# A change to a kernel

A Trainium2 kernel in raw Bass. Each change is traced through the code before it is run; then its result is given, and at the end why.

## The inputs

From the reference program:

~~~python
kernel_name = 'mk_lm_tower_d2_tok_ids1024_r4_1f61da'
~~~

The reference program's inputs, by name, type and shape:

~~~text
x: int32 [8, 256]
L0_tok_head_weight_proj: float32 [256, 256]
L0_tok_head_weight: float32 [256, 5002]
L0_tok_tail_weight_proj_0: float32 [256, 64]
L0_tok_tail_weight_0: float32 [64, 15000]
L0_tok_tail_weight_proj_1: float32 [256, 16]
L0_tok_tail_weight_1: float32 [16, 30000]
L0_attn_Wq: float32 [4, 256, 256]
L0_attn_bq: float32 [4, 256]
L0_attn_Wk: float32 [4, 256, 256]
L0_attn_bk: float32 [4, 256]
L0_attn_Wv: float32 [4, 256, 256]
L0_attn_bv: float32 [4, 256]
L0_attn_Wo: float32 [4, 256, 256]
L0_attn_bo: float32 [4, 256]
L0_attn_ln1_s: float32 [4, 256]
L0_attn_ln1_b: float32 [4, 256]
L0_attn_W1: float32 [4, 256, 1024]
L0_attn_b1: float32 [4, 1024]
L0_attn_W2: float32 [4, 1024, 256]
L0_attn_b2: float32 [4, 256]
L0_attn_ln2_s: float32 [4, 256]
L0_attn_ln2_b: float32 [4, 256]
L0_ffn_Ws1: float32 [256, 128]
L0_ffn_Ws2: float32 [128, 256]
L0_ffn_W1: float32 [8, 256, 128]
L0_ffn_W2: float32 [8, 128, 256]
L0_ffn_Wr: float32 [256, 8]
L1_attn_Wq: float32 [16, 16, 16]
L1_attn_Wp: float32 [256, 256]
L1_attn_bp: float32 [256]
L1_ffn_gate_weight: float32 [64, 256]
L1_ffn_e_bias: float32 [64]
L1_ffn_w1: float32 [64, 128, 256]
L1_ffn_w2: float32 [64, 256, 128]
L1_ffn_w3: float32 [64, 128, 256]
L1_ffn_shared_gate: float32 [256, 256]
L1_ffn_shared_up: float32 [256, 256]
L1_ffn_shared_down: float32 [256, 256]
~~~

## The kernel

This version passes the check below. Parts that the changes do not touch are left out, as marked.

~~~python
import numpy as np
import concourse.bass as bass
from concourse import mybir
from contextlib import ExitStack
F32 = mybir.dt.float32
BF16 = mybir.dt.bfloat16
I32 = mybir.dt.int32
U32 = mybir.dt.uint32
ALU = mybir.AluOpType
ACT = mybir.ActivationFunctionType
AX = mybir.AxisListType
P = 128
T = 2048
D = 256
KD = D // P
NT = T // P
CH = 512
NC = T // CH
TPC = CH // P
# ... lines 20 to 36 left out
    def link(self, ins):
        self.n += 1
        ins.then_inc(self.sem, 1)
        self.eng.wait_ge(self.sem, self.base + self.n)
def make_identity(nc, ident, made, eng):
    eng.memset(ident[:, :], 0.0).then_inc(made, 1)
    eng.wait_ge(made, 1)
    eng.affine_select(out=ident[:, :], in_=ident[:, :], compare_op=ALU.not_equal, fill=1.0,
                      base=0, pattern=[[-1, P]], channel_multiplier=1).then_inc(made, 1)
    eng.wait_ge(made, 2)
def normalise(dve, chain, src, stats, mv, veps, eps, veps_ready, rstd_ready, rstd_count, rstd, dst, carrier):
    n = src.shape[1]
    for j in range(n):
        last = dve.bn_stats(stats[:, j, :], src[:, j, :])
    chain.link(last)
    dve.memset(carrier[:, :], 0.0)
    for j in range(n):
        last = dve.bn_aggr(mv[:, j, :], stats[:, j, :])
    chain.link(last)
    dve.tensor_scalar(veps[:, 0:n], mv[:, 0:n, 1], eps, None, ALU.add).then_inc(veps_ready, 1)
    dve.wait_ge(rstd_ready, rstd_count)
    for j in range(n):
        last = dve.tensor_scalar(dst[:, j, :], src[:, j, :], mv[:, j, 0:1], rstd[:, j:j + 1],
                                 ALU.subtract, ALU.mult)
    return last
def embed_phase(nc, ctx0, g, a):
    ctx = ExitStack()
    with nc.cleanup_on_exit(), ctx:
        def sb(name, shape, dt=F32):
            return ctx.enter_context(nc.sbuf_tensor(name, shape, dt))
        def pb(name, shape, dt=F32):
            return ctx.enter_context(nc.psum_tensor(name, shape, dt))
# ... lines 69 to 75 left out
        stats = sb("e_stats", [P, TPC, 6])
        mv = sb("e_mv", [P, TPC, 2])
        veps = sb("e_veps", [P, TPC])
        rstd = sb("e_rstd", [P, TPC])
        mhalf = sb("e_mhalf", [P, TPC])
        xn = sb("e_xn", [P, TPC, D])
# ... lines 82 to 94 left out
        s_ve = sem("e_veps_ready")
        s_rs = sem("e_rstd_ready")
        s_xn = sem("e_xn_ready")
# ... lines 98 to 103 left out
        ident, h, XT = g["ident"], g["h"], g["XT"]
# ... lines 105 to 113 left out
        def _(pool):
            make_identity(nc, ident, s_id, pool)
            pool.memset(g["ones"][:, :], 1.0)
            pool.memset(mhalf[:, :], -0.5).then_inc(s_mh, 1)
            pool.wait_ge(s_idx, 1)
            pool.wait_ge(s_mh, 1)
            def norm(c):
                pool.wait_ge(s_ve, c + 1)
                pool.tensor_tensor(rstd[:, :], veps[:, :], mhalf[:, :], ALU.pow).then_inc(s_rs, 1)
            for c in range(NC):
# ... lines 124 to 132 left out
                if c:
                    norm(c - 1)
            norm(NC - 1)
        @block.vector
        def _(dve):
            chain = Chain(dve, s_dve)
            dve.memset(rows[:, 0:TPC, :], 0.0).then_inc(s_zero, 1)
            dve.wait_ge(s_ids, 16)
            for i in range(3):
                last = dve.tensor_scalar(idx[:, i, :], ids[:, :], float(-CUTS[i]), None, ALU.add)
            last.then_inc(s_idx, 1)
            dve.memset(rows[:, TPC:, :], 0.0).then_inc(s_zero, 1)
            for c in range(NC):
# ... lines 146 to 148 left out
                hc = h[:, c * TPC:(c + 1) * TPC, :]
                normalise(dve, chain, hc, stats, mv, veps, 1e-5, s_ve, s_rs, c + 1, rstd, xn, g["carrier"]).then_inc(s_xn, 1)
        @block.tensor
        def _(pe):
            pe.wait_ge(s_id, 2)
            def rows_transposed(t):
# ... lines 155 to 158 left out
                for k in range(3):
                    w = P if k < 2 else EW - 2 * P
                    last = pe.transpose(pT[t % 2][0:w, k * P:(k + 1) * P], rows[:, t, k * P:k * P + w], ident[:, :])
                last.then_inc(s_t, 1)
            def xn_transposed(c):
                pe.wait_ge(s_xn, c + 1)
                if c:
                    pe.wait_ge(s_xc, c)
                to_columns(pe, pX, xn, ident).then_inc(s_xt, 1)
            rows_transposed(0)
            for t in range(NT):
# ... lines 170 to 179 left out
                if t % TPC == LATE and t > TPC:
                    xn_transposed(t // TPC - 1)
            xn_transposed(NC - 1)
        @block.scalar
        def _(act):
            def xT_copied(c):
                act.wait_ge(s_xt, c + 1)
                for k in range(KD):
                    last = act.activation(XT[:, k, c * CH:(c + 1) * CH], pX[k][:, :], ACT.Copy)
                last.then_inc(s_xc, 1)
            for t in range(NT + 1):
                if t < NT:
                    act.wait_ge(s_t, t + 1)
                    if t >= 2:
                        act.wait_ge(s_y, t - 1)
                    act.activation(rowsT[:, t % 2, 0:2, :], pT[t % 2][:, 0:2 * P].rearrange("p (k q) -> p k q", k=2), ACT.Copy)
                    w = EW - 2 * P
                    act.activation(rowsT[0:w, t % 2, 2, :], pT[t % 2][0:w, 2 * P:3 * P], ACT.Copy).then_inc(s_tc, 1)
                if t:
                    act.wait_ge(s_y, t)
                    act.activation(h[:, t - 1, :], pY[(t - 1) % 2][:, 0:D], ACT.Copy, scale=SCALE_EMB).then_inc(s_h, 1)
# ... lines 201 to 206 stand in the diff
STEPS_BEFORE, LOOPS = 2, (ITEMS - 4) // NC
def products_before(s):
    return 0 if s == 0 else 4 * KD + PER_STEP * (s - 1)
def steps(eng, body):
    for s in range(STEPS_BEFORE):
        body(s, 0)
    with eng.Fori(0, LOOPS) as l:
        for s in range(STEPS_BEFORE, STEPS_BEFORE + NC):
            body(s, l)
    for s in range(STEPS_BEFORE + NC * LOOPS, ITEMS + 2):
        body(s, 0)
def blocks_phase(nc, ctx0, g, a):
    ctx = ExitStack()
    with nc.cleanup_on_exit(), ctx:
        def sb(name, shape, dt=F32):
            return ctx.enter_context(nc.sbuf_tensor(name, shape, dt))
        def pb(name, shape, dt=F32):
            return ctx.enter_context(nc.psum_tensor(name, shape, dt))
        def sem(name):
            return nc.alloc_semaphore(name)
        ident, XT = g["ident"], g["XT"]
# ... lines 228 to 254 left out
        xn = [sb(f"b_xn{i}", [P, TPC, D]) for i in range(2)]
        stats = sb("b_stats", [P, TPC, 6])
        mv = sb("b_mv", [P, TPC, 2])
        veps = sb("b_veps", [P, TPC])
        rstd = sb("b_rstd", [P, TPC])
        mhalf = sb("b_mhalf", [P, TPC])
        nil = sb("b_nil", [P, D])
        ring = [pb(f"b_ring{i}", [P, CH]) for i in range(RING)]
        pN = pb("b_pN", [P, TPC, D])
# ... lines 264 to 279 left out
        s_n = sem("b_rows_natural")
        s_nf = sem("b_pN_free")
        s_ve = sem("b_veps_ready")
        s_rs = sem("b_rstd_ready")
# ... lines 284 to 323 left out
        def _(pe):
            def body(s, l):
# ... lines 326 to 340 left out
                def qkv(j, tiles=range(KD)):
                    c = s % NC
                    for m in tiles:
                        product(KD, lambda k: wqkv[:, j, k, m * P:(m + 1) * P], lambda k: XT[:, k, c * CH:(c + 1) * CH])
                def to_rows(src, n):
                    if n:
                        pe.wait_ge(s_nf, 2 * NC * l + n)
                    for j in range(TPC):
                        for k in range(KD):
                            last = pe.transpose(pN[:, j, k * P:(k + 1) * P], src[:, k, j * P:(j + 1) * P], ident[:, :])
                    last.then_inc(s_n, 1)
                def to_columns(src, done):
                    for j in range(TPC):
                        for k in range(KD):
                            last = pe.transpose(pR[k][:, j * P:(j + 1) * P], src[:, j, k * P:(k + 1) * P], ident[:, :])
# ... lines 356 to 365 left out
                if ln1(s):
                    pe.wait_ge(s_s1, NC * l + s)
                    to_rows(s1, n)
# ... lines 369 to 371 left out
                if ln2(s):
                    pe.wait_ge(s_s2, NC * l + s - 1)
                    to_rows(s2, n)
                if s < ITEMS:
                    qkv(2, range(0, KD - 1))
                if ln1(s):
# ... lines 378 to 380 left out
                    to_columns(xn[0], s_r1)
# ... lines 382 to 390 left out
                if ln2(s):
                    pe.wait_ge(s_xn2, NC * l + s - 1)
                    pe.wait_ge(s_x1, min(ITEMS, s) + NC * l)
                    to_columns(xn[1], s_r2)
# ... lines 395 to 408 left out
        def _(act):
# ... lines 410 to 412 left out
            def body(s, l):
# ... lines 414 to 473 left out
                if ln2(s):
                    act.wait_ge(s_r2, NC * l + s - 1)
                    c = (s - 2) % NC
                    for m in range(KD):
                        last = act.activation(XT[:, m, c * CH:(c + 1) * CH], pR[m][:, :], ACT.Identity,
# ... lines 479 to 492 left out
        def _(pool):
            pool.memset(mhalf[:, :], -0.5).then_inc(s_mh, 1)
# ... lines 495 to 497 left out
            with pool.Fori(0, ITEMS) as i:
                for j in range(2):
                    pool.wait_ge(s_ve, 2 * i + j + 1)
                    pool.tensor_tensor(rstd[:, :], veps[:, :], mhalf[:, :], ALU.pow).then_inc(s_rs, 1)
# ... lines 502 to 505 left out
        def _(dve):
# ... lines 507 to 509 left out
            def body(s, l):
                chain = Chain(dve, s_dve, chain_at(s, l))
                n = norms_before(s)
                if ln1(s):
                    dve.wait_ge(s_a, NC * l + s)
                    c = (s - 1) % NC
                    dve.tensor_tensor(s1[:, :, :], a2[:, :, :], XT[:, :, c * CH:(c + 1) * CH], ALU.add).then_inc(s_s1, 1)
                if ln2(s):
                    dve.wait_ge(s_ff, KD * (NC * l + s - 1))
                    c = (s - 2) % NC
                    dve.tensor_tensor(s2[:, :, :], ffo[:, :, :], X1T[:, :, c * CH:(c + 1) * CH], ALU.add).then_inc(s_s2, 1)
                if ln1(s):
                    n += 1
                    dve.wait_ge(s_n, 2 * NC * l + n)
                    last = normalise(dve, chain, pN, stats, mv, veps, 1e-6, s_ve, s_rs, 2 * NC * l + n, rstd, xn[0], g["carrier"])
# ... lines 525 to 527 left out
                if ln2(s):
                    n += 1
                    dve.wait_ge(s_n, 2 * NC * l + n)
                    last = normalise(dve, chain, pN, stats, mv, veps, 1e-6, s_ve, s_rs, 2 * NC * l + n, rstd, xn[1], g["carrier"])
# ... lines 532 to 534 left out
                if s < ITEMS:
                    dve.wait_ge(s_qkv, NC * l + s + 1)
                    chain.link(dve.tensor_scalar(em1[:, :, :, :], eqk[:, :, :, :], -1.0, None, ALU.add))
                    for m in range(KD):
                        for b in range(2):
                            o = slice(b * SEQ, (b + 1) * SEQ)
                            last = dve.scalar_tensor_tensor(K[:, m, o], em1[:, 1, m, o], 1.0, rqk[:, 1, m, o],
                                                            ALU.add, ALU.add, accum_out=ksum[:, 2 * m + b:2 * m + b + 1])
                    last = dve.scalar_tensor_tensor(Q[:, :, :], em1[:, 0, :, :], 1.0, rqk[:, 0, :, :], ALU.add, ALU.add)
                    chain.link(last)
                    for m in range(KD):
                        for b in range(2):
                            o = slice(b * SEQ, (b + 1) * SEQ)
                            dve.scalar_tensor_tensor(g["junk"][:, 2 * m + b, :], K[:, m, o], 1.0, vv[:, m, o], ALU.mult, ALU.mult,
                                                     accum_out=kv[:, 2 * m + b:2 * m + b + 1])
                            last = dve.tensor_scalar(den[:, m, o], Q[:, m, o], ksum[:, 2 * m + b:2 * m + b + 1], 1e-6,
                                                     ALU.mult, ALU.add)
                    chain.link(last)
                    chain.link(dve.reciprocal(rec[:, :, :], den[:, :, :]))
                    for m in range(KD):
                        for b in range(2):
                            o = slice(b * SEQ, (b + 1) * SEQ)
                            last = dve.scalar_tensor_tensor(mix[:, m, o], Q[:, m, o], kv[:, 2 * m + b:2 * m + b + 1],
                                                            rec[:, m, o], ALU.mult, ALU.mult)
                    last.then_inc(s_mix, 1)
                    chain.n += 1
                    dve.sem_inc(s_dve, 1)
                want = 2 * ln1(s) + 2 * ln2(s) + 5 * (s < ITEMS)
                assert chain.n == want, (s, chain.n, want)
            steps(dve, body)
def to_rows(pe, out, src, col, ident):
    for j in range(TPC):
        for k in range(KD):
            last = pe.transpose(out[:, j, k * P:(k + 1) * P], src[:, k, col + j * P:col + (j + 1) * P], ident[:, :])
    return last
def to_columns(pe, out, src, ident):
    for j in range(TPC):
        for k in range(KD):
            last = pe.transpose(out[k][:, j * P:(j + 1) * P], src[:, j, k * P:(k + 1) * P], ident[:, :])
    return last
EXPERTS0 = 8
def shared0_phase(nc, ctx0, g, a):
    ctx = ExitStack()
    with ctx:
        def sb(name, shape, dt=F32):
            return ctx.enter_context(nc.sbuf_tensor(name, shape, dt))
        def pb(name, shape, dt=F32):
            return ctx.enter_context(nc.psum_tensor(name, shape, dt))
        def sem(name):
            return ctx.enter_context(nc.semaphore(name))
        ident, h, XT, prob = g["ident"], g["h"], g["XT"], g["prob"]
# ... lines 586 to 596 stand in the diff
        top = sb("f_top", [P, TPC, 8])
        gap = sb("f_gap", [P, TPC])
        egap = sb("f_egap", [P, TPC])
        tot = sb("f_tot", [P, TPC])
        rw = sb("f_rw", [P, TPC])
        whole = sb("f_whole", [P, TPC])
        most = sb("f_most", [P, 1])
        pN = pb("f_pN", [P, TPC, D])
        pR = [pb(f"f_pR{i}", [P, CH]) for i in range(KD)]
        pL = pb("f_pL", [P, 512])
        pH = pb("f_pH", [P, CH])
# ... lines 608 to 610 left out
        s_n = sem("f_rows_natural")
        s_nr = sem("f_rows_added")
        s_ve = sem("f_veps_ready")
        s_rs = sem("f_rstd_ready")
        s_xn = sem("f_xn_ready")
        s_r = sem("f_xn_transposed")
# ... lines 617 to 619 left out
        s_sq = sem("f_square_ready")
# ... lines 621 to 624 left out
        s_d = sem("f_down_done")
        s_ha = sem("f_h_added")
        s_dve = sem("f_dve_steps")
        s_mo = sem("f_most_ready")
        s_c = sem("f_count_done")
        block = ctx.enter_context(nc.Block())
        @block.sync
        def _(sp):
            sp.dma_start(ws1[:, :, :], a["ws1"].rearrange("(k p) n -> p k n", p=P)).then_inc(s_w, 16)
            sp.dma_start(ws2[:, :], a["ws2"]).then_inc(s_w, 16)
# ... lines 635 to 649 stand in the diff
                if c:
                    pe.wait_ge(s_re, c)
                for k in range(KD):
                    last = pe.matmul(pH[:, :], ws1[:, k, :], XT[:, k, c * CH:(c + 1) * CH], start=(k == 0), stop=(k == KD - 1))
                last.then_inc(s_h1, 1)
                if c:
                    pe.wait_ge(s_lr, c)
                for j in range(TPC):
                    for k in range(KD):
# ... lines 659 to 664 stand in the diff
                for j in range(TPC):
                    last = pe.matmul(pD[:, j, :], act2[:, j * P:(j + 1) * P], ws2[:, :], start=True, stop=True)
                last.then_inc(s_d, 1)
            pe.wait_ge(s_mo, 1)
# ... lines 669 to 690 stand in the diff
            for c in range(NC):
                hc = h[:, c * TPC:(c + 1) * TPC, :]
# ... lines 693 to 701 stand in the diff
                for j in range(TPC):
                    last = dve.max(top[:, j, :], pL[:, j * EXPERTS0:(j + 1) * EXPERTS0])
                chain.link(last)
                dve.tensor_tensor(gap[:, :], top[:, :, 1], top[:, :, 0], ALU.subtract).then_inc(s_gap, 1)
                dve.wait_ge(s_eg, c + 1)
                chain.link(dve.tensor_scalar(tot[:, :], egap[:, :], 1.0, None, ALU.add))
                chain.link(dve.reciprocal(rw[:, :], tot[:, :]))
                chain.link(dve.tensor_scalar(whole[:, :], rw[:, :], 1.0, None, ALU.is_ge))
                for j in range(TPC):
                    last = dve.tensor_scalar(prob[:, c * TPC + j, :], pL[:, j * EXPERTS0:(j + 1) * EXPERTS0],
                                             top[:, j, 0:1], whole[:, j:j + 1], ALU.is_equal, ALU.mult)
                last.then_inc(s_lr, 1)
                dve.wait_ge(s_d, c + 1)
                dve.tensor_tensor(hc, hc, pD[:, :, :], ALU.add).then_inc(s_ha, 1)
            dve.wait_ge(s_lr, NC)
            dve.tensor_reduce(most[:, :], prob[:, :, :], AX.XY, ALU.max).then_inc(s_mo, 1)
            dve.wait_ge(s_c, 1)
# ... lines 719 to 721 left out
def routed0_phase(nc, ctx0, g, a):
    ctx = ExitStack()
    with ctx:
        def sb(name, shape, dt=F32):
            return ctx.enter_context(nc.sbuf_tensor(name, shape, dt))
        def sem(name):
            return ctx.enter_context(nc.semaphore(name))
        h, XT, prob, flag = g["h"], g["XT"], g["prob"], g["routed"]
# ... lines 730 to 739 left out
        s_sq = sem("r_square_ready")
# ... lines 741 to 754 left out
        def _(pe):
            any_routed = pe.value_load(flag[0:1, 0:1], min_val=0, max_val=P)
            with pe.If(any_routed > 0):
                pe.sem_inc(s_d, 1)
                with pe.Fori(0, EXPERTS0) as e:
                    pe.wait_ge(s_w, 32 * e + 32)
                    for c in range(NC):
                        for k in range(KD):
                            last = pe.matmul(pH[:, :], w1[:, k, :], XT[:, k, c * CH:(c + 1) * CH], start=(k == 0), stop=(k == KD - 1))
                        last.then_inc(s_h1, 1)
                        pe.wait_ge(s_sq, NC * e + c + 1)
# ... lines 766 to 780 left out
        def _(dve):
            any_routed = dve.value_load(flag[0:1, 0:1], min_val=0, max_val=P)
            with dve.If(any_routed > 0):
                dve.sem_inc(s_ha, 1)
                with dve.Fori(0, EXPERTS0) as e:
                    dve.tensor_copy(pe_col[:, :], prob[:, :, bass.ds(e, 1)]).then_inc(s_pr, 1)
                    dve.wait_ge(s_pr, e + 1)
                    for c in range(NC):
                        dve.wait_ge(s_re, NC * e + c + 1)
                        dve.tensor_tensor(act2[:, :], relu[:, :], relu[:, :], ALU.mult).then_inc(s_sq, 1)
                        dve.wait_ge(s_d, NC * e + c + 2)
                        for j in range(TPC):
                            t = c * TPC + j
                            last = dve.scalar_tensor_tensor(h[:, t, :], pD[:, j, :], pe_col[:, t:t + 1], h[:, t, :],
                                                            ALU.mult, ALU.add)
# ... lines 796 to 805 left out
HW = P // QUAD
PACKS = 3
def queries_phase(nc, ctx0, g, a):
    ctx = ExitStack()
    with ctx:
        def sb(name, shape, dt=F32):
            return ctx.enter_context(nc.sbuf_tensor(name, shape, dt))
        def pb(name, shape, dt=F32):
            return ctx.enter_context(nc.psum_tensor(name, shape, dt))
        def sem(name):
# ... lines 816 to 826 stand in the diff
        rest = sb("q_rest", [P, KD, CH])
        pR = [pb(f"q_pR{i}", [P, CH]) for i in range(KD)]
        pQ = [pb(f"q_pQ{i}", [P, CH]) for i in range(KD)]
        pN = [pb(f"q_pN{i}", [P, 2, D]) for i in range(2)]
        s_z = sem("q_weights_zeroed")
        s_w = sem("q_weights_loaded")
        s_c = sem("q_constants_made")
        s_dve = sem("q_dve_steps")
        s_ve = sem("q_veps_ready")
        s_rs = sem("q_rstd_ready")
        s_xn = sem("q_xn_ready")
        s_r = sem("q_xn_transposed")
        s_x = sem("q_xT_ready")
        s_q = sem("q_projected")
        s_n = sem("q_rows_projected")
# ... lines 842 to 852 left out
                p0 = hd % 8 * DH
                sp.dma_start(wq[p0:p0 + DH, hd // 8, p0:p0 + DH], a["wq1"][hd]).then_inc(s_w, 16)
            for c in range(NC):
                sp.wait_ge(s_p3, c + 1)
                for i in range(SPLIT):
                    sp.dma_start(g["qparts"][i].rearrange("(k p) t -> p k t", p=P)[:, :, c * CH:(c + 1) * CH],
                                 part[:, c % 2, i, :, :]).then_inc(s_st[c % 2], 16)
            for i in range(2):
                sp.wait_ge(s_st[i], 16 * SPLIT * NC // 2)
        @block.gpsimd
# ... lines 863 to 886 stand in the diff
                for k in range(KD):
                    last = pe.matmul(pQ[k][:, :], wq[:, k, :], xT[:, c % 2, k, :], start=True, stop=True)
                last.then_inc(s_q, 1)
                if c:
                    pe.wait_ge(s_ne, c)
                for j in range(TPC):
                    for k in range(KD):
# ... lines 894 to 906 stand in the diff
                for k in range(KD):
                    last = act.activation(part[:, c % 2, 0, k, :], pQ[k][:, :], ACT.Copy)
# ... lines 909 to 929 stand in the diff
                for k in range(KD):
                    last = dve.tensor_tensor(rest[:, k, :], pQ[k][:, :], part[:, c % 2, 0, k, :], ALU.subtract)
                last.then_inc(s_r1, 1)
                dve.wait_ge(s_n, c + 1)
                for i in range(2):
                    last = dve.tensor_copy(qn[:, c * TPC + 2 * i:c * TPC + 2 * i + 2, :, :],
                                           pN[i][:, :, :].rearrange("p a (h d) -> p a h d", d=DH))
                last.then_inc(s_ne, 1)
                dve.wait_ge(s_p2, c + 1)
                dve.wait_ge(s_r1, c + 1)
                dve.tensor_tensor(part[:, c % 2, 2, :, :], rest[:, :, :], part[:, c % 2, 1, :, :], ALU.subtract).then_inc(s_p3, 1)
            dve.wait_ge(s_ne, NC)
def attention_phase(nc, ctx0, g, a):
    ctx = ExitStack()
    with ctx:
        def sb(name, shape, dt=F32):
            return ctx.enter_context(nc.sbuf_tensor(name, shape, dt))
        def pb(name, shape, dt=F32):
            return ctx.enter_context(nc.psum_tensor(name, shape, dt))
        def sem(name):
            return ctx.enter_context(nc.semaphore(name))
        ident, h, qn, sel = g["ident"], g["h"], g["qn"], g["sel"]
# ... lines 952 to 981 left out
        s_nr = sem("a_max_parts_ready")
# ... lines 983 to 989 left out
        s_r = sem("a_quad_transposed")
# ... lines 991 to 1028 left out
        def _(pe):
# ... lines 1030 to 1041 left out
            def maxima_transposed(i, l):
                pe.wait_ge(s_nr, 3 * (PACKS * l + i) + 3)
# ... lines 1044 to 1069 left out
            def quad_transposed(i, l, k):
# ... lines 1071 to 1073 left out
                for nt in range(NTS):
                    last = pe.transpose(pR[:, nt, :], OT[:, k % 2, nt * P:(nt + 1) * P], ident[:, :])
                last.then_inc(s_r, 1)
            def y_transposed(i, l):
                pe.wait_ge(s_y, QUADS * (PACKS * l + i + 1) + 1)
                pe.wait_ge(s_nte, min(i + 2, SEQS) if isinstance(l, int) else PACKS * l + i + 2)
                for nt in range(NTS):
                    for k in range(KD):
                        last = pe.transpose(pC[:, k, nt * P:(nt + 1) * P], y[:, nt, k * P:(k + 1) * P], ident[:, :])
# ... lines 1083 to 1120 left out
        def _(act):
# ... lines 1122 to 1127 left out
            def quad_copied(i, l, k):
                n = QUADS * (PACKS * l + i) + k
                act.wait_ge(s_o, QUAD * (n + 1) + 4)
                act.wait_ge(s_r, n + 1)
# ... lines 1132 to 1154 left out
        def _(dve):
# ... lines 1156 to 1158 left out
            def split(i, l):
# ... lines 1160 to 1163 left out
                dve.tensor_copy(npart[:, :, 0:HEADS], nmax[:, :, :]).then_inc(s_nr, 1)
                dve.wait_ge(s_nr, 3 * n + 1)
                dve.tensor_tensor(nrest[:, :, :], nmax[:, :, :], npart[:, :, 0:HEADS], ALU.subtract).then_inc(s_sp, 1)
                dve.wait_ge(s_sp, n + 1)
                dve.tensor_copy(npart[:, :, HEADS:2 * HEADS], nrest[:, :, :]).then_inc(s_nr, 1)
                dve.wait_ge(s_nr, 3 * n + 2)
                dve.tensor_tensor(npart[:, :, 2 * HEADS:SPLIT * HEADS], nrest[:, :, :], npart[:, :, HEADS:2 * HEADS], ALU.subtract)\
                    .then_inc(s_nr, 1)
            def divide(i, l, k):
                n = QUADS * (PACKS * l + i) + k
                quad = pR[:, :, :].rearrange("p t (g c) -> p t g c", c=HW)
                dve.wait_ge(s_r, n + 3)
# ... lines 1176 to 1179 left out
                dve.tensor_tensor(y[:, :, k * QUAD * DH:(k + 1) * QUAD * DH].rearrange("p t (g d) -> p t g d", d=DH),
                                  quad[:, :, :, 0:DH], rrec[:, k, :, :].unsqueeze(3).to_broadcast([P, NTS, QUAD, DH]), ALU.mult)\
                    .then_inc(s_y, 1)
            def add(i, l):
# ... lines 1184 to 1186 left out
                dve.tensor_tensor(rows, rows, pH[:, :, :], ALU.add).then_inc(s_h, 1)
            def body(i, l):
                for hd in range(HEADS):
# ... lines 1190 to 1199 left out
                    if i and hd == 9:
                        add(i - 1, l)
            dve.wait_ge(s_one, 4)
            dve.sem_inc(s_y, 1)
            for i in range(2):
                dve.sem_inc(s_r, 1)
# ... lines 1206 to 1212 left out
            add(SEQS - 1, 0)
# ... lines 1214 to 1228 left out
def router_phase(nc, ctx0, g, a):
    ctx = ExitStack()
    with ctx:
        def sb(name, shape, dt=F32):
            return ctx.enter_context(nc.sbuf_tensor(name, shape, dt))
        def pb(name, shape, dt=F32):
            return ctx.enter_context(nc.psum_tensor(name, shape, dt))
        def sem(name):
            return ctx.enter_context(nc.semaphore(name))
        ident, h, idx, ones_b, before = (g[n] for n in ("ident", "h", "idx", "ones_b", "before"))
# ... lines 1239 to 1243 left out
        hc = sb("m_hc", [P, TPC, D])
        stats = sb("m_stats", [P, NT, 6])
        mv = sb("m_mv", [P, NT, 2])
        veps = sb("m_veps", [P, NT])
        rstd = sb("m_rstd", [P, NT])
        mhalf = sb("m_mhalf", [P, NT])
        mvc = sb("m_mvc", [P, TPC, 2])
        rstdc = sb("m_rstdc", [P, TPC])
        xn = sb("m_xn", [P, TPC, D])
# ... lines 1253 to 1302 left out
        s_c = sem("m_constants_made")
        s_cc = sem("m_constants_cast")
        s_dve = sem("m_dve_steps")
        s_ve = sem("m_veps_ready")
        s_rs = sem("m_rstd_ready")
        s_xn = sem("m_xn_ready")
        s_xd = sem("m_rows_stored")
        s_r = sem("m_xn_transposed")
# ... lines 1311 to 1334 left out
        def _(sp):
# ... lines 1336 to 1343 left out
            with sp.Fori(0, NC) as l:
                sp.wait_ge(s_xn, l + 1)
                sp.dma_start(g["xrows"][bass.ds(l * CH, CH), :].rearrange("(j p) d -> p j d", p=P), xn[:, :, :]).then_inc(s_xd, 16)
# ... lines 1347 to 1349 left out
        def _(pool):
            pool.memset(zeros[:, :], 0.0).then_inc(s_z, 1)
            pool.memset(mhalf[:, :], -0.5).then_inc(s_c, 1)
            pool.memset(ones_b[:, :], 1.0).then_inc(s_c, 1)
            pool.memset(before[:, :], 1.0).then_inc(s_c, 1)
            pool.memset(lower[:, :, :], 1.0).then_inc(s_c, 1)
            pool.wait_ge(s_c, 4)
            pool.affine_select(out=before[:, :], in_=before[:, :], compare_op=ALU.is_gt, fill=0.0, base=0,
                               pattern=[[1, P]], channel_multiplier=-1).then_inc(s_c, 1)
            pool.affine_select(out=lower[:, :, :], in_=lower[:, :, :], compare_op=ALU.is_gt, fill=0.0, base=0,
                               pattern=[[1, NG], [-1, NG]], channel_multiplier=0).then_inc(s_c, 1)
            pool.iota(first_i[:, :], [[CAP, NEXP]], base=1, channel_multiplier=0).then_inc(s_c, 1)
            pool.iota(tok_i[:, :], [[P, NT]], base=0, channel_multiplier=1).then_inc(s_c, 1)
            pool.wait_ge(s_zd, 16)
            pool.wait_ge(s_cc, 2)
            pool.wait_ge(s_ve, 1)
            pool.tensor_tensor(rstd[:, :], veps[:, :], mhalf[:, :], ALU.pow).then_inc(s_rs, 1)
# ... lines 1367 to 1385 left out
        def _(pe):
            pe.wait_ge(s_c, 8)
            pe.wait_ge(s_w, 80)
            def logits(l, opening):
                pe.wait_ge(s_xn, l + 1)
                if not opening:
                    pe.wait_ge(s_h, l - 1 + 1)
                to_columns(pe, pR, xn, ident).then_inc(s_r, 1)
# ... lines 1394 to 1429 left out
        def _(act):
            def scores(l, opening):
                act.wait_ge(s_r, l + 1)
# ... lines 1433 to 1448 left out
        def _(dve):
            dve.wait_ge(s_c, 8)
# ... lines 1451 to 1457 left out
            PRE = 2
            chain = Chain(dve, s_dve)
            for t in range(NT):
                last = dve.bn_stats(stats[:, t, :], h[:, t, :])
            chain.link(last)
            for t in range(NT):
                last = dve.bn_aggr(mv[:, t, :], stats[:, t, :])
            chain.link(last)
            dve.tensor_scalar(veps[:, :], mv[:, :, 1], 1e-5, None, ALU.add).then_inc(s_ve, 1)
            dve.wait_ge(s_rs, 1)
            XLINKS, LINKS = 1, 25
            def rows_normalised(l, chain):
                dve.tensor_copy(mvc[:, :, :], mv[:, bass.ds(l * TPC, TPC), :])
                dve.tensor_copy(rstdc[:, :], rstd[:, bass.ds(l * TPC, TPC)])
                chain.link(dve.tensor_copy(hc[:, :, :], h[:, bass.ds(l * TPC, TPC), :]))
                dve.wait_ge(s_xd, 16 * l + 16)
                for j in range(TPC):
                    last = dve.tensor_scalar(xn[:, j, :], hc[:, j, :], mvc[:, j, 0:1], rstdc[:, j:j + 1],
                                             ALU.subtract, ALU.mult)
                last.then_inc(s_xn, 1)
            def shared_added(l):
                dve.wait_ge(s_d, l + 1)
                for i in range(2):
                    rows = h[:, bass.ds(l * TPC + 2 * i, 2), :]
                    last = dve.tensor_tensor(rows, rows, pR[i][:, :].rearrange("p (a b) -> p a b", a=2), ALU.add)
                last.then_inc(s_h, 1)
            def body(l, opening, last_chunk):
                chain = Chain(dve, s_dve, PRE + XLINKS + (XLINKS + LINKS) * l)
                link = chain.link
                dve.wait_ge(s_sc, l + 1)
                link(dve.tensor_tensor(sfc[:, :, :], score[:, :, :],
                                       ebias[:, :].unsqueeze(1).to_broadcast([P, TPC, NEXP]), ALU.add))
                by_group = sfc[:, :, :].rearrange("p t (g e) -> p (t g) e", g=NG)
                dve.memset(g["carrier"][:, :], 0.0)
# ... lines 1492 to 1494 left out
                link(dve.tensor_tensor(gs[:, :, :].rearrange("p t g -> p (t g)"), top2[:, :, 0], top2[:, :, 1], ALU.add))
# ... lines 1496 to 1501 left out
                link(dve.tensor_tensor(eql[:, :, :], eq[:, :, :], low, ALU.mult))
                link(dve.tensor_tensor(gt[:, :, :], gt[:, :, :], eql[:, :, :], ALU.add))
                link(dve.tensor_reduce(rank[:, :], gt[:, :, :].rearrange("p t (g o) -> p (t g) o", o=NG), AX.X, ALU.add))
                link(dve.tensor_scalar(keep[:, :], rank[:, :], TG - 0.5, None, ALU.is_lt))
                link(dve.tensor_tensor(kept[:, :, :].rearrange("p t (g e) -> p (t g) e", g=NG), by_group,
                                       keep[:, :].unsqueeze(2).to_broadcast([P, TPC * NG, EPG]), ALU.mult))
                link(dve.tensor_scalar(cand[:, :, :], kept[:, :, :], 0.0, None, ALU.add))
                dve.memset(g["carrier"][:, :], 0.0)
# ... lines 1510 to 1512 left out
                dve.memset(g["carrier"][:, :], 0.0)
# ... lines 1514 to 1518 left out
                dve.tensor_tensor(w[:, :, :], score[:, :, :], M[:, :, :], ALU.mult).then_inc(s_w8, 1)
                if not opening:
                    shared_added(l - 1)
                if not last_chunk:
                    rows_normalised(l + 1, chain)
                dve.wait_ge(s_w8, l + 1)
                link(dve.tensor_reduce(wsum[:, :], w[:, :, :], AX.X, ALU.add))
                link(dve.tensor_scalar(wsum2[:, :], wsum[:, :], 1e-20, 1.0 / ROUTE_SCALE, ALU.add, ALU.mult))
                link(dve.reciprocal(wrec[:, :], wsum2[:, :]))
                link(dve.tensor_tensor(wfull[:, :, :], w[:, :, :], wrec[:, :].unsqueeze(2).to_broadcast([P, TPC, NEXP]), ALU.mult))
                dve.wait_ge(s_p, l + 1)
                dve.tensor_tensor(slot[:, :, :], pP[:, :, :], first[:, :].unsqueeze(1).to_broadcast([P, TPC, NEXP]), ALU.add)
                link(dve.scalar_tensor_tensor(valid[:, :, :], pP[:, :, :], float(CAP), M[:, :, :], ALU.is_lt, ALU.mult))
                dve.tensor_tensor(wv[:, :, :], wfull[:, :, :], valid[:, :, :], ALU.mult)
                dve.tensor_reduce(mch[:, :], M[:, :, :].rearrange("p t e -> p e t"), AX.X, ALU.add)
                link(dve.tensor_tensor(slot1[:, :, :], slot[:, :, :], valid[:, :, :], ALU.mult))
                dve.memset(g["carrier"][:, :], 0.0)
# ... lines 1536 to 1539 left out
                dve.tensor_scalar(idx[:, bass.ds(l * TPC, TPC), :], s8[:, :, :], -1.0, None, ALU.add).then_inc(s_ix, 1)
                dve.tensor_tensor(cum[0][:, :], cum[0][:, :], mch[:, :], ALU.add)
                dve.wait_ge(s_f, l + 1)
                link(dve.tensor_scalar(some[:, :, :].rearrange("o t k -> o (t k)"), pF[0:1, :], 0.5, None, ALU.is_gt))
                link(dve.tensor_reduce(kcnt[:, :], some[:, :, :].rearrange("o t (q s) -> o t q s", s=KSTEP)[:, :, :, 0], AX.X, ALU.add))
                link(dve.tensor_scalar(kcnt[:, :], kcnt[:, :], 1.0, None, ALU.max))
                dve.tensor_scalar(kall[:, bass.ds(l * TPC, TPC)], kcnt[:, :], 16.0 * KSTEP, None, ALU.mult)
# ... lines 1547 to 1551 left out
                for f in range(KS):
                    dve.wait_ge(s_sg, KS * l + f + 1)
                    last = dve.tensor_tensor(sgg[:, f, :], sg[:, f, :], pA[2 * f][:, :], ALU.mult)
                link(last)
                for f in range(KS):
                    last = dve.tensor_tensor(hid[:, f, :], sgg[:, f, :], pA[2 * f + 1][:, :], ALU.mult)
                last.then_inc(s_hd, 1)
                assert chain.n == LINKS + (not last_chunk) * XLINKS, chain.n
            chain = Chain(dve, s_dve, PRE)
            rows_normalised(0, chain)
# ... lines 1562 to 1564 left out
            chain = Chain(dve, s_dve, PRE + (XLINKS + LINKS) * NC)
            for t in range(RINGX, NT, RINGX):
                chain.link(dve.tensor_tensor(kall[:, t:t + RINGX], kall[:, t:t + RINGX], kall[:, t - RINGX:t], ALU.add))
            chain.link(dve.tensor_reduce(kall[:, NT:NT + 1], kall[:, NT - RINGX:NT], AX.X, ALU.add))
# ... lines 1569 to 1578 left out
def experts_phase(nc, ctx0, g, a):
    ctx = ExitStack()
    with ctx:
        def sb(name, shape, dt=F32):
            return ctx.enter_context(nc.sbuf_tensor(name, shape, dt))
        def pb(name, shape, dt=F32):
            return ctx.enter_context(nc.psum_tensor(name, shape, dt))
        def sem(name):
            return ctx.enter_context(nc.semaphore(name))
        ident, taken, ones_b, before = g["ident"], g["taken"], g["ones_b"], g["before"]
# ... lines 1589 to 1622 left out
        s_c = sem("x_chosen_counted")
# ... lines 1624 to 1689 left out
        def _(pe):
            pe.matmul(pX[0][:, 0:P], taken[:, :], ones_b[:, :], start=True, stop=True).then_inc(s_c, 1)
# ... lines 1692 to 1703 left out
            def body(s, l):
                i0 = RINGX * l
                pe.wait_ge(s_rw[s % RINGX], 16 * SPE * (l + s // RINGX + 1))
                for i in range(SPE):
                    for k in range(KD):
                        last = pe.transpose(pX[s % 2][:, k * CAP + i * P:k * CAP + (i + 1) * P],
                                            rows[:, s % RINGX, i, k * P:(k + 1) * P], ident[:, :])
# ... lines 1711 to 1760 left out
        def _(dve):
# ... lines 1762 to 1765 left out
            for i in range(2):
                dve.tensor_scalar(expert[:, i, :], expert_i[:, :], float(-NEXP * i), None, ALU.add)
            dve.wait_ge(s_c, 1)
# ... lines 1769 to 1773 left out
            dve.scalar_tensor_tensor(sel[:, :], unit[:, :], place[:, :], chosen[:, :], ALU.is_equal, ALU.mult).then_inc(s_se, 1)
            link(dve.tensor_scalar(below[:, :], unit[0:1, 0:NEXP:RINGX], count[:, :], None, ALU.is_lt))
            link(dve.tensor_reduce(groups[:, :], below[:, :], AX.X, ALU.add))
            dve.tensor_copy(counts[:, 0:1], count[:, :])
            dve.tensor_scalar(counts[:, 1:2], groups[:, :], 1.0, 16.0, ALU.add, ALU.mult)
# ... lines 1779 to 1781 left out
            link(dve.scalar_tensor_tensor(past[:, :], pU[0][0:1, 1, P:2 * P], 0.0, spare[:, :], ALU.is_equal, ALU.mult))
            link(dve.scalar_tensor_tensor(erow[:, 1, :], pU[0][0:1, 1, P:2 * P], float(NEXP), past[:, :], ALU.add, ALU.add))
            dve.sem_inc(s_tb, 1)
            n_chosen = load_chosen(dve)
            def body(s, l):
                if 1 <= s:
# ... lines 1788 to 1790 left out
                    dve.tensor_tensor(sgg[:, e % RINGX, :], sg[:, e % RINGX, :], pU[e % 2][:, 0, :], ALU.mult).then_inc(s_g1, 1)
                    dve.wait_ge(s_g1, n)
                    dve.tensor_tensor(hid[:, e % RINGX, :], sgg[:, e % RINGX, :], pU[e % 2][:, 1, :], ALU.mult).then_inc(s_hd, 1)
            expert_steps(dve, n_chosen, body)
def combine_phase(nc, ctx0, g, a, out):
    ctx = ExitStack()
    with ctx:
        def sem(name):
            return ctx.enter_context(nc.semaphore(name))
# ... lines 1800 to 1832 left out
        def _(dve):
            for i in range(RINGX):
                dve.memset(yg[:, i, :, :], 0.0).then_inc(s_z, 1)
            def weights(t):
                for k in range(TOPK):
                    last = dve.scalar_tensor_tensor(match[:, t * TOPK + k, :], slot1[:, t, :], s8[:, t, k:k + 1], wv[:, t, :],
                                                    ALU.is_equal, ALU.mult, accum_out=wk[:, t, k:k + 1])
# ... lines 1840 to 1842 left out
            for t in range(NT):
                dve.wait_ge(s_sc, t + 1)
                dve.tensor_reduce(total[:, t % 2, :], yg[:, t % RINGX, :, :].rearrange("p k d -> p d k"), AX.X, ALU.add).then_inc(s_t, 1)
                dve.wait_ge(s_t, t + 1)
                dve.tensor_tensor(h[:, t, :], h[:, t, :], total[:, t % 2, :], ALU.add).then_inc(s_a, 1)
# ... lines 1848 to 1864 left out
def second_layer_tensors(nc, ctx, g):
    g["ident_b"] = ctx.enter_context(nc.sbuf_tensor("ident_b", [P, P], BF16))
    g["qn"] = ctx.enter_context(nc.sbuf_tensor("qn", [P, NT, HEADS, DH], F32))
    g["sel"] = ctx.enter_context(nc.sbuf_tensor("sel", [P, HEADS, P], BF16))
    g["idx"] = ctx.enter_context(nc.sbuf_tensor("idx", [P, NT, TOPK], I32))
# ... lines 1870 to 1874 left out
    g["taken"] = ctx.enter_context(nc.sbuf_tensor("taken", [P, P], BF16))
    g["ones_b"] = ctx.enter_context(nc.sbuf_tensor("ones_b", [P, P], BF16))
    g["before"] = ctx.enter_context(nc.sbuf_tensor("before", [P, P], BF16))
def build(nc, a, out):
    ctx = ExitStack()
    with ctx:
        g = {}
        g["ident"] = ctx.enter_context(nc.sbuf_tensor("ident", [P, P], F32))
        g["ones"] = ctx.enter_context(nc.sbuf_tensor("ones", [P, P], F32))
        g["h"] = ctx.enter_context(nc.sbuf_tensor("h", [P, NT, D], F32))
        g["XT"] = ctx.enter_context(nc.sbuf_tensor("XT", [P, KD, T], F32))
        g["prob"] = ctx.enter_context(nc.sbuf_tensor("prob", [P, NT, EXPERTS0], F32))
        g["routed"] = ctx.enter_context(nc.sbuf_tensor("routed", [P, 1], I32))
# ... lines 1888 to 1891 left out
        g["carrier"] = ctx.enter_context(nc.sbuf_tensor("carrier", [P, 1], F32))
# ... lines 1893 to 1939 left out
~~~

## The check

Each version is built for the chip and then run in the instruction-level simulator with its race detector on. The run must end, and the outputs must be finite and agree with the reference within bounds. A version can fail by a data race, a semaphore race, a deadlock, NaN or inf, wrong values, a read of memory that it has not written, or a refusal by the build. The simulator fills memory that was never written with NaN and refuses most reads of bytes that still belong to an earlier tile.

## Change 1, to the kernel above

~~~diff
--- before.py
+++ after.py
@@ -201,6 +201,19 @@
                 if t % TPC == LATE + 1 and t > TPC + 1:
                     xT_copied(t // TPC - 1)
             xT_copied(NC - 1)
+def normaliser(dve, chain, last_stats, h, stats, mv, veps, eps, veps_ready, rstd_ready, rstd):
+    chain.link(last_stats)
+    for t in range(NT):
+        last = dve.bn_aggr(mv[:, t, :], stats[:, t, :])
+    chain.link(last)
+    dve.tensor_scalar(veps[:, :], mv[:, :, 1], eps, None, ALU.add).then_inc(veps_ready, 1)
+    dve.wait_ge(rstd_ready, 1)
+    def rows_scaled(c, dst):
+        for j in range(TPC):
+            t = c * TPC + j
+            last = dve.tensor_scalar(dst[:, j, :], h[:, t, :], mv[:, t, 0:1], rstd[:, t:t + 1], ALU.subtract, ALU.mult)
+        return last
+    return rows_scaled
 ITEMS = BLOCKS * NC
 RING = 4
 PER_STEP = 3 * KD + KF + KD + KD
@@ -586,11 +599,11 @@
         ws1 = sb("f_ws1", [P, KD, P])
         ws2 = sb("f_ws2", [P, D])
         wr = sb("f_wr", [P, KD, EXPERTS0])
-        stats = sb("f_stats", [P, TPC, 6])
-        mv = sb("f_mv", [P, TPC, 2])
-        veps = sb("f_veps", [P, TPC])
-        rstd = sb("f_rstd", [P, TPC])
-        mhalf = sb("f_mhalf", [P, TPC])
+        stats = sb("f_stats", [P, NT, 6])
+        mv = sb("f_mv", [P, NT, 2])
+        veps = sb("f_veps", [P, NT])
+        rstd = sb("f_rstd", [P, NT])
+        mhalf = sb("f_mhalf", [P, NT])
         xn = sb("f_xn", [P, TPC, D])
         relu = sb("f_relu", [P, CH])
         act2 = sb("f_act2", [P, CH])
@@ -635,15 +648,17 @@
             sp.dma_start(wr[:, :, :], a["wr"].rearrange("(k p) n -> p k n", p=P)).then_inc(s_w, 16)
         @block.tensor
         def _(pe):
-            to_rows(pe, pN, XT, 0, ident).then_inc(s_n, 1)
             for c in range(NC):
+                if c:
+                    pe.wait_ge(s_nr, c)
+                to_rows(pe, pN, XT, c * CH, ident).then_inc(s_n, 1)
+            def xn_transposed(c):
                 pe.wait_ge(s_xn, c + 1)
                 if c:
                     pe.wait_ge(s_x, c)
                 to_columns(pe, pR, xn, ident).then_inc(s_r, 1)
-                if c + 1 < NC:
-                    pe.wait_ge(s_nr, c + 1)
-                    to_rows(pe, pN, XT, (c + 1) * CH, ident).then_inc(s_n, 1)
+            xn_transposed(0)
+            for c in range(NC):
                 pe.wait_ge(s_x, c + 1)
                 if c == 0:
                     pe.wait_ge(s_w, 48)
@@ -659,6 +674,8 @@
                         last = pe.matmul(pL[:, j * EXPERTS0:(j + 1) * EXPERTS0], XT[:, k, c * CH + j * P:c * CH + (j + 1) * P],
                                          wr[:, k, :], start=(k == 0), stop=(k == KD - 1))
                 last.then_inc(s_l, 1)
+                if c + 1 < NC:
+                    xn_transposed(c + 1)
                 pe.wait_ge(s_sq, c + 1)
                 if c:
                     pe.wait_ge(s_ha, c)
@@ -669,22 +686,27 @@
             pe.matmul(pL[:, 0:1], g["ones"][:, :], most[:, :], start=True, stop=True).then_inc(s_c, 1)
         @block.scalar
         def _(act):
-            for c in range(NC):
+            def x_copied(c):
                 act.wait_ge(s_r, c + 1)
                 for k in range(KD):
                     last = act.activation(XT[:, k, c * CH:(c + 1) * CH], pR[k][:, :], ACT.Copy)
                 last.then_inc(s_x, 1)
+            x_copied(0)
+            for c in range(NC):
                 act.wait_ge(s_h1, c + 1)
+                if c:
+                    act.wait_ge(s_sq, c)
                 act.activation(relu[:, :], pH[:, :], ACT.Relu).then_inc(s_re, 1)
+                if c + 1 < NC:
+                    x_copied(c + 1)
                 act.wait_ge(s_gap, c + 1)
                 act.activation(egap[:, :], gap[:, :], ACT.Exp).then_inc(s_eg, 1)
         @block.gpsimd
         def _(pool):
             pool.memset(mhalf[:, :], -0.5).then_inc(s_mh, 1)
             pool.wait_ge(s_mh, 1)
-            for c in range(NC):
-                pool.wait_ge(s_ve, c + 1)
-                pool.tensor_tensor(rstd[:, :], veps[:, :], mhalf[:, :], ALU.pow).then_inc(s_rs, 1)
+            pool.wait_ge(s_ve, 1)
+            pool.tensor_tensor(rstd[:, :], veps[:, :], mhalf[:, :], ALU.pow).then_inc(s_rs, 1)
         @block.vector
         def _(dve):
             chain = Chain(dve, s_dve)
@@ -693,9 +715,15 @@
                 dve.wait_ge(s_n, c + 1)
                 dve.tensor_tensor(hc, hc, pN[:, :, :], ALU.add).then_inc(s_nr, 1)
                 dve.wait_ge(s_nr, c + 1)
-                if c:
-                    dve.wait_ge(s_r, c)
-                normalise(dve, chain, hc, stats, mv, veps, 1e-5, s_ve, s_rs, c + 1, rstd, xn, g["carrier"]).then_inc(s_xn, 1)
+                for t in range(c * TPC, (c + 1) * TPC):
+                    last = dve.bn_stats(stats[:, t, :], h[:, t, :])
+            rows_scaled = normaliser(dve, chain, last, h, stats, mv, veps, 1e-5, s_ve, s_rs, rstd)
+            rows_scaled(0, xn).then_inc(s_xn, 1)
+            for c in range(NC):
+                hc = h[:, c * TPC:(c + 1) * TPC, :]
+                if c + 1 < NC:
+                    dve.wait_ge(s_r, c + 1)
+                    rows_scaled(c + 1, xn).then_inc(s_xn, 1)
                 dve.wait_ge(s_re, c + 1)
                 dve.tensor_tensor(act2[:, :], relu[:, :], relu[:, :], ALU.mult).then_inc(s_sq, 1)
                 dve.wait_ge(s_l, c + 1)
@@ -816,11 +844,11 @@
             return ctx.enter_context(nc.semaphore(name))
         ident, h, qn = g["ident"], g["h"], g["qn"]
         wq = sb("q_wq", [P, KD, P])
-        stats = sb("q_stats", [P, TPC, 6])
-        mv = sb("q_mv", [P, TPC, 2])
-        veps = sb("q_veps", [P, TPC])
-        rstd = sb("q_rstd", [P, TPC])
-        mhalf = sb("q_mhalf", [P, TPC])
+        stats = sb("q_stats", [P, NT, 6])
+        mv = sb("q_mv", [P, NT, 2])
+        veps = sb("q_veps", [P, NT])
+        rstd = sb("q_rstd", [P, NT])
+        mhalf = sb("q_mhalf", [P, NT])
         xn = sb("q_xn", [P, 2, TPC, D])
         xT = sb("q_xT", [P, 2, KD, CH])
         part = sb("q_part", [P, 2, SPLIT, KD, CH], BF16)
@@ -863,24 +891,26 @@
         def _(pool):
             pool.memset(wq[:, :, :], 0.0).then_inc(s_z, 1)
             pool.memset(mhalf[:, :], -0.5).then_inc(s_c, 1)
+            pool.wait_ge(s_c, 1)
+            pool.wait_ge(s_ve, 1)
+            pool.tensor_tensor(rstd[:, :], veps[:, :], mhalf[:, :], ALU.pow).then_inc(s_rs, 1)
             sel = g["sel"]
             pool.memset(sel[:, :, :], 0.0).then_inc(s_c, 1)
             for i in range(SPLIT):
                 pool.wait_ge(s_c, 2 + i)
                 pool.affine_select(out=sel[:, :, :], in_=sel[:, :, :], compare_op=ALU.not_equal, fill=1.0,
                                    base=-HEADS * i, pattern=[[-1, HEADS], [0, P]], channel_multiplier=1).then_inc(s_c, 1)
-            for c in range(NC):
-                pool.wait_ge(s_ve, c + 1)
-                pool.tensor_tensor(rstd[:, :], veps[:, :], mhalf[:, :], ALU.pow).then_inc(s_rs, 1)
             pool.wait_ge(s_c, 2 + SPLIT)
         @block.tensor
         def _(pe):
             pe.wait_ge(s_w, 16 * HEADS)
-            for c in range(NC):
+            def xn_transposed(c):
                 pe.wait_ge(s_xn, c + 1)
                 if c:
                     pe.wait_ge(s_x, c)
                 to_columns(pe, pR, xn[:, c % 2, :, :], ident).then_inc(s_r, 1)
+            xn_transposed(0)
+            for c in range(NC):
                 pe.wait_ge(s_x, c + 1)
                 if c:
                     pe.wait_ge(s_r1, c)
@@ -894,13 +924,19 @@
                         last = pe.matmul(pN[j // 2][:, j % 2, k * P:(k + 1) * P], xT[:, c % 2, k, j * P:(j + 1) * P], wq[:, k, :],
                                          start=True, stop=True)
                 last.then_inc(s_n, 1)
+                if c + 1 < NC:
+                    xn_transposed(c + 1)
         @block.scalar
         def _(act):
-            for c in range(NC):
+            def x_copied(c):
                 act.wait_ge(s_r, c + 1)
+                if c >= 2:
+                    act.wait_ge(s_n, c - 1)
                 for k in range(KD):
                     last = act.activation(xT[:, c % 2, k, :], pR[k][:, :], ACT.Copy)
                 last.then_inc(s_x, 1)
+            x_copied(0)
+            for c in range(NC):
                 act.wait_ge(s_q, c + 1)
                 if c >= 2:
                     act.wait_ge(s_st[c % 2], 16 * SPLIT * (c // 2))
@@ -909,21 +945,22 @@
                 last.then_inc(s_p1, 1)
                 act.wait_ge(s_r1, c + 1)
                 act.activation(part[:, c % 2, 1, :, :], rest[:, :, :], ACT.Copy).then_inc(s_p2, 1)
+                if c + 1 < NC:
+                    x_copied(c + 1)
         @block.vector
         def _(dve):
             chain = Chain(dve, s_dve)
-            def norm(c):
-                hl = h[:, c * TPC:(c + 1) * TPC, :]
-                normalise(dve, chain, hl, stats, mv, veps, 1e-5, s_ve, s_rs, c + 1, rstd, xn[:, c % 2, :, :], g["carrier"])\
-                    .then_inc(s_xn, 1)
             dve.tensor_copy(g["ident_b"][:, :], ident[:, :]).then_inc(s_dve, 1)
             chain.n += 1
-            norm(0)
+            for t in range(NT):
+                last = dve.bn_stats(stats[:, t, :], h[:, t, :])
+            rows_scaled = normaliser(dve, chain, last, h, stats, mv, veps, 1e-5, s_ve, s_rs, rstd)
+            rows_scaled(0, xn[:, 0, :, :]).then_inc(s_xn, 1)
             for c in range(NC):
                 if c + 1 < NC:
                     if c >= 1:
                         dve.wait_ge(s_r, c)
-                    norm(c + 1)
+                    rows_scaled(c + 1, xn[:, (c + 1) % 2, :, :]).then_inc(s_xn, 1)
                 dve.wait_ge(s_p1, c + 1)
                 if c:
                     dve.wait_ge(s_p3, c)
~~~

### Trace

1. Hunks in order.
 - New `normaliser`: links the last bn_stats, runs 16 bn_aggr, links, computes `veps`, increments `veps_ready`, waits `rstd_ready` at 1, and returns `rows_scaled(c, dst)`.
 - shared0: `stats`, `mv`, `veps`, `rstd`, `mhalf` go from TPC=4 to NT=16.
 - shared0 PE: four `to_rows` into pN first, then `xn_transposed(0)`; `xn_transposed(c+1)` now sits between the pL and pD products (s_nr, s_n, s_xn, s_x, s_r).
 - shared0 ACT: `x_copied` is hoisted one chunk ahead, with a new wait on s_sq before relu. Pool does one pow (s_ve, s_rs).
 - shared0 DVE: a first loop over all chunks (add, bn_stats), then `rows_scaled(0)`, then `rows_scaled(c+1)` per trip behind s_r.
 - queries: the same widening; Pool's pow moves before `sel`; PE's transpose and ACT's copy of chunk c+1 are now written at the end of trip c, in the same order of work as before; a wait on s_n precedes xT reuse; DVE takes statistics for all 16 tiles first.

2. `normaliser`, operands. `mv[:, :, 1]` is [P,16], `veps[:, :]` is [P,16], and `mhalf` and `rstd` are [P,16], so shapes agree. All are SBUF fp32, so the Pool pow touches no PSUM. The scalars `mv[:, t, 0:1]` and `rstd[:, t:t + 1]` are [P,1] and fp32. Both callers pass their own widened tensors. Growth per phase is 528 bytes per partition (704 against 176), which is small.

3. Is a same-engine read after write left open in `normaliser`? The Trainium skill's VectorE page says a DRAIN does not make such a read safe. bn_stats to bn_aggr is closed by `chain.link(last_stats)`, whose increment sits on the newest of the in-order bn_stats. bn_aggr to `veps` is closed by the second link. `rows_scaled` reads `mv` after that link, and reads `rstd` after `wait_ge(rstd_ready, 1)`.
 The old `dve.memset(carrier...)` between link and bn_aggr is gone. Did it order anything? It writes only `carrier`, which no printed line reads, and the router in the passing kernel runs link then bn_aggr with no memset. The data order rests on the wait alone, which remains.

4. shared0 PE opening. c=0: `to_rows` fills pN, s_n=1. DVE waits s_n 1, adds into h[0:4], s_nr=1, waits it, then bn_stats 0..3. c=1: PE waits s_nr 1 and overwrites pN, s_n=2. Last: PE waits s_nr 3, s_n=4; DVE waits s_n 4, s_nr=4. pN is never rewritten before its reader is done, and bn_stats reads h behind `wait_ge(s_nr, c + 1)`.

5. Does ACT overwrite XT while `to_rows` still reads it? All `to_rows` are issued on PE before the first `to_columns`, and s_r rises on a later PE instruction. The TensorE page states matmuls complete in program order. `x_copied(0)` waits s_r 1, so all four reads of the old XT are finished. The order is sound for chunks 1 to 3 too.

6. shared0 steady state, values by hand.
 - DVE: `rows_scaled(0)` gives s_xn=1. PE: transposes to pR, s_r=1. ACT: `x_copied(0)`, s_x=1.
 - Trip 0: PE waits s_x 1 and s_w 48, writes pH, s_h1=1; writes pL, s_l=1; `xn_transposed(1)` waits s_xn 2 and s_x 1. DVE waits s_r 1, rewrites xn, s_xn=2, so the single xn buffer is free. s_x 1 says pR has been copied out. s_r=2.
 - ACT trip 0: s_h1 1, relu, s_re=1, `x_copied(1)` on s_r 2, s_x=2, then s_gap 1.
 - DVE: s_re 1, act2, s_sq=1; s_l 1, max, gap, s_gap=1; s_eg 1; prob, s_lr=1; s_d 1; h add, s_ha=1. PE pD needs s_sq 1, which precedes DVE's wait on s_d.
 Could ACT sit in `x_copied(1)` while DVE needs exp? `x_copied(1)` needs s_r 2, which needs s_xn 2, posted before DVE's wait for s_re. No cycle forms.

7. Trip 1: PE waits s_x 2, s_re 1 (pH read), s_lr 1 (pL read); `xn_transposed(2)` waits s_xn 3, which DVE posts after s_r 2; then s_sq 2 and s_ha 1 for pD. ACT waits s_h1 2, then s_sq 1. relu is a single buffer, and the earlier ordering through xn is gone; the new `act.wait_ge(s_sq, c)` covers the read by act2's multiply. act2 is rewritten only after DVE passed s_d 1. DVE rewrites gap after s_eg 1, and ACT rewrites egap only after s_gap 2, which follows DVE's linked read of egap.
 Trip 3: no further transpose or copy; s_x=4, s_h1=4, s_d=4. DVE leaves with s_ha=4.

8. Does the h add corrupt a later normalisation? The add of trip c changes tiles 4c..4c+3. `rows_scaled(c+1)` ran before it and reads other tiles; `rows_scaled(c+2)` reads tiles not yet added. Statistics were taken before any pD add, as in the old order per chunk. For trip 3, s_re 4 follows s_h1 4, s_x 4, s_r 4, s_xn 4, so the reads of h are complete. Values match.
 Banks: pN 2, pR 2, pL 1, pH 1, leaving 2 for pD; unchanged.

9. queries Pool. mhalf makes s_c=1, waited; s_ve 1; pow; sel memset s_c=2; selects wait 2, 3, 4 and raise it to 3, 4, 5; final wait 2+3=5. Each wait is met by one fixed set of increments from one engine. Does the early wait on s_ve block anything DVE needs? wq's memset and s_z precede it, and DVE reaches `veps` after only `ident_b` and statistics. PE's wait for s_w hangs on nothing after the pow. Chain: the ident_b increment gives s_dve=1, links wait 2 and 3, consistent with `chain.n += 1`.

10. queries pipeline. Trip 0: s_x 1, pQ, s_q=1; pN, s_n=1; `xn_transposed(1)` on s_xn 2 and s_x 1. ACT: part0, s_p1=1; s_r1 1; part1, s_p2=1; `x_copied(1)` on s_r 2. DVE: `rows_scaled(1)` first, s_xn=2; s_p1 1; rest; s_n 1; s_ne=1; s_p2 1; s_p3=1. No engine waits on a later step of another.
 Trip 1: DVE writes xn[0] after s_r 1. PE rewrites pQ after s_r1 1, itself behind s_p1 1, so both readers are done; pN after s_ne 1. `x_copied(2)` writes xT[0] after s_n 1, which follows chunk 0's pQ and pN products. Trip 2: `x_copied(3)` waits s_n 2 for xT[1]; part[0] waits 48 on s_st[0]. Trip 3 drains: s_n=4, s_ne=4. `rest` is rewritten after s_p2 and s_p3 of the earlier chunk.

11. Are reads of all h at the start of queries covered? The old `norm(c)` also read h without a phase-local wait; the code closing the previous phase is left out, and nothing in the diff adds a writer of h here.

12. Weighing: no open hazard, cycle or illegal operand was found. The riskiest access is relu's rewrite a chunk ahead in shared0, closed by `act.wait_ge(s_sq, c)`; next is xT reuse, closed by `act.wait_ge(s_n, c - 1)`. The left-out lines are the remaining doubt. The forecast is a pass.

Verdict before the run: it passes the check (chance of passing: 90 in 100).

### Result

The version passed the check.

## Why change 1 passed

A near version failed with a data race:

~~~text
RaceCondition: Single-core race (core 0)
READ(q_mhalf) without proper synchronization with prior op WRITE(q_mhalf) which is Pool instruction #115, but this READ is only synchronized with Pool instructions through #113.
Prior Instruction I-4125 :  PL Memset out=[dt.float32@q_mhalf_set:[[16, 128], [1, 16]]] mode=Const constant=3204448256  update:S[q_constants_made]++1
Current Instruction I-4127 :  PL TensorTensor wait:S[q_veps_ready]>=1 out=[dt.float32@q_rstd_set:[[16, 128], [1, 16]]] in=[dt.float32@q_veps_set:[[16, 128], [1, 16]], dt.float32@q_mhalf_set:[[16, 128], [1, 16]]] op=AluOpType.pow  update:S[q_rstd_ready]++1
~~~

From that version to this one:

~~~diff
--- before.py
+++ after.py
@@ -892,4 +892,5 @@
             pool.memset(wq[:, :, :], 0.0).then_inc(s_z, 1)
             pool.memset(mhalf[:, :], -0.5).then_inc(s_c, 1)
+            pool.wait_ge(s_c, 1)
             pool.wait_ge(s_ve, 1)
             pool.tensor_tensor(rstd[:, :], veps[:, :], mhalf[:, :], ALU.pow).then_inc(s_rs, 1)
~~~

The easiest place to break is the Pool block of `queries_phase`. Before the change, the `pow` ran after the `affine_select` loop, whose `pool.wait_ge(s_c, 2 + i)` had already covered the `mhalf` memset's increment. The change moves the `pow` ahead of that loop, so the old cover is gone. The new `pool.wait_ge(s_c, 1)` replaces it: at that point the only increment of `s_c` issued is the memset's own, so the value 1 means that the memset is complete.

The near version differs by that one line. Its message names READ(q_mhalf) by the TensorTensor I-4127 against WRITE(q_mhalf) by the Memset I-4125, with the read synchronized only through Pool #113 while the write is #115. The `pow` then waits only on `q_veps_ready`, which DVE raises and which says nothing of the memset.

The deciding rule is the checker's, from the message: program order on Pool does not order a read after a write. The Trainium skill's GPSIMD page states the chip hazard for partitions that a different core wrote. Here both operands cover the same 128 partitions from the same start, so the page does not show this pair failing on a chip; not run there. In `shared0_phase` the same pair keeps `pool.wait_ge(s_mh, 1)`.

The trace in hindsight. The forecast was right. Step 9 holds the deciding fact, "mhalf makes s_c=1, waited; s_ve 1; pow", but records it in passing: it does not say that the old cover came from the `sel` waits, and step 12 ranks relu and xT reuse above it.

Recounted: 704 − 176 = 528 bytes; the s_st wait is 16 · 3 · 1 = 48; the relu and xT waits are as quoted.

Step 9 takes SPLIT as 3, whose definition is left out, and its remark on PE's s_w wait rests on a left-out SP part. Step 8 gives pD two banks without its printed allocation. Step 11 rests on the left-out end of the previous phase; the pass settles these for the simulator only.

To carry over. When a Pool instruction is moved ahead of a block of waits, check which of those waits had covered its operands' writes, and whether a wait or an explicit drain that covers those writes now stands before it.
